# A change to a kernel

A Trainium2 kernel in Tile for eight cores. Each change is traced through the code before it is run; then its result is given, and at the end why.

## The reference

~~~python
import numpy as np
import jax
import jax.numpy as jnp
def _softmax(x, axis=-1):
    return jax.nn.softmax(x, axis=axis)
def _gelu(x):
    return jax.nn.gelu(x, approximate=True)
def _silu(x):
    return jax.nn.silu(x)
def _sigmoid(x):
    return jax.nn.sigmoid(x)
def _layernorm(x, axis=-1, eps=1e-05):
    m = jnp.mean(x, axis=axis, keepdims=True)
    v = jnp.var(x, axis=axis, keepdims=True)
    return (x - m) / jnp.sqrt(v + eps)
def _scatter_add(tgt, idx, src, axis=0):
    return tgt.at[idx].add(src)
def _segment_sum(src, seg, n):
    return jax.ops.segment_sum(src, seg, n)
kernel_name = 'mk_prb_d1_jaxref_r4_9d6eb3'
def setup_float32(seed: int=0):
    np.random.seed(seed)
    _w = jnp.asarray
    def _L0_attn_setup():
        import jax, jax.numpy as jnp
        import numpy as np
        N_HEAD = 16
        MA_K = 0.02
        LEAKY_SLOPE = 0.02
        NEG_INF = -1000000000.0
        def _heads(t, H):
            B, T, C = t.shape
            return t.reshape(B, T, H, C // H).transpose(0, 2, 1, 3)
        key = jax.random.key(0)
        k1, k2, k3, k4 = jax.random.split(key, 4)
        B, T, C = (2, 512, 256)
        x = jax.random.normal(k1, (B, T, C), dtype=jnp.float32)
        s = 1.0 / np.sqrt(C)
        W_attn = jax.random.normal(k2, (C, 2 * C), dtype=jnp.float32) * s
        W_k2 = jax.random.normal(k3, (C, C), dtype=jnp.float32) * s
        W_proj = jax.random.normal(k4, (C, C), dtype=jnp.float32) * s
        return {'x': x, 'W_attn': W_attn, 'W_k2': W_k2, 'W_proj': W_proj}
    _L0_attn_in = _L0_attn_setup()
    def _L0_ffn_setup():
        import jax, jax.numpy as jnp
        import numpy as np
        DIM = 256
        def _reference_tuple_inner(x, W_r, W_k, W_v, mu_r, mu_k):
            B, T, C = x.shape
            x_prev = jnp.concatenate([jnp.zeros((B, 1, C), x.dtype), x[:, :-1, :]], axis=1)
            xr = mu_r * x + (1.0 - mu_r) * x_prev
            xk = mu_k * x + (1.0 - mu_k) * x_prev
            r = jax.nn.sigmoid(jnp.einsum('btc,dc->btd', xr, W_r))
            k = jnp.einsum('btc,dc->btd', xk, W_k)
            k_act = jnp.square(jax.nn.relu(k))
            out = r * jnp.einsum('btc,dc->btd', k_act, W_v)
            new_state = x[:, -1, :]
            return (out, new_state)
        key = jax.random.key(0)
        ks = jax.random.split(key, 6)
        B, T, C = (8, 512, DIM)
        x = jax.random.normal(ks[0], (B, T, C), dtype=jnp.float32)
        s = 1.0 / np.sqrt(C)
        W_r = jax.random.uniform(ks[1], (C, C), jnp.float32, -s, s)
        W_k = jax.random.uniform(ks[2], (C, C), jnp.float32, -s, s)
        W_v = jax.random.uniform(ks[3], (C, C), jnp.float32, -s, s)
        mu_r = jax.random.uniform(ks[4], (C,), jnp.float32)
        mu_k = jax.random.uniform(ks[5], (C,), jnp.float32)
        return {'x': x, 'W_r': W_r, 'W_k': W_k, 'W_v': W_v, 'mu_r': mu_r, 'mu_k': mu_k}
    _L0_ffn_in = _L0_ffn_setup()
    _d = {'L0_attn_x': _L0_attn_in['x'], 'L0_attn_W_attn': _L0_attn_in['W_attn'], 'L0_attn_W_k2': _L0_attn_in['W_k2'], 'L0_attn_W_proj': _L0_attn_in['W_proj'], 'L0_ffn_W_r': _L0_ffn_in['W_r'], 'L0_ffn_W_k': _L0_ffn_in['W_k'], 'L0_ffn_W_v': _L0_ffn_in['W_v'], 'L0_ffn_mu_r': _L0_ffn_in['mu_r'], 'L0_ffn_mu_k': _L0_ffn_in['mu_k']}
    _x0 = _d['L0_attn_x']
    _d['L0_attn_x'] = jax.random.normal(jax.random.fold_in(jax.random.key(0), 1), (4, 2048, 256), dtype=_x0.dtype)
    del _x0
    return _d
def reference_float32(L0_attn_x, L0_attn_W_attn, L0_attn_W_k2, L0_attn_W_proj, L0_ffn_W_r, L0_ffn_W_k, L0_ffn_W_v, L0_ffn_mu_r, L0_ffn_mu_k):
    def _L0_attn_ref(x, W_attn, W_k2, W_proj):
        import jax, jax.numpy as jnp
        import numpy as np
        N_HEAD = 16
        MA_K = 0.02
        LEAKY_SLOPE = 0.02
        NEG_INF = -1000000000.0
        def _heads(t, H):
            B, T, C = t.shape
            return t.reshape(B, T, H, C // H).transpose(0, 2, 1, 3)
        B, T, C = x.shape
        H = N_HEAD
        d = C // H
        scale = 1.0 / jnp.sqrt(jnp.asarray(d, x.dtype))
        qk = x @ W_attn
        q, k = jnp.split(qk, 2, axis=-1)
        q = _heads(q, H)
        k = _heads(k, H)
        v = _heads(x, H)
        scores = jnp.einsum('bhtd,bhsd->bhts', q, k) * scale
        causal = jnp.tril(jnp.ones((T, T), dtype=bool))
        scores = jnp.where(causal, scores, NEG_INF)
        attn = jax.nn.softmax(scores, axis=-1)
        y = jnp.einsum('bhts,bhsd->bhtd', attn, v)
        e = v[:, :, 1:, :] - y[:, :, :-1, :]
        k2 = _heads(x[:, :-1, :] @ W_k2, H)
        q2 = q[:, :, 1:, :]
        qa = -jax.nn.leaky_relu(-q2 * scale, negative_slope=LEAKY_SLOPE)
        ka = jax.nn.sigmoid(MA_K * (k2 * scale))
        w = jnp.einsum('bhtd,bhsd->bhts', qa, ka)
        w = jnp.tril(w)
        y2 = jnp.einsum('bhts,bhsd->bhtd', w, e)
        y2 = jnp.concatenate([jnp.zeros_like(y2[:, :, :1, :]), y2], axis=2)
        def merge(t):
            return t.transpose(0, 2, 1, 3).reshape(B, T, C)
        return merge(y) @ W_proj + merge(y2) @ W_proj
    def _L0_ffn_ref(x, W_r, W_k, W_v, mu_r, mu_k):
        import jax, jax.numpy as jnp
        import numpy as np
        DIM = 256
        def _reference_tuple_inner(x, W_r, W_k, W_v, mu_r, mu_k):
            B, T, C = x.shape
            x_prev = jnp.concatenate([jnp.zeros((B, 1, C), x.dtype), x[:, :-1, :]], axis=1)
            xr = mu_r * x + (1.0 - mu_r) * x_prev
            xk = mu_k * x + (1.0 - mu_k) * x_prev
            r = jax.nn.sigmoid(jnp.einsum('btc,dc->btd', xr, W_r))
            k = jnp.einsum('btc,dc->btd', xk, W_k)
            k_act = jnp.square(jax.nn.relu(k))
            out = r * jnp.einsum('btc,dc->btd', k_act, W_v)
            new_state = x[:, -1, :]
            return (out, new_state)
        return _reference_tuple_inner(x, W_r, W_k, W_v, mu_r, mu_k)[0]
    x = L0_attn_x
    xn = _layernorm(x, axis=-1)
    x = x + _L0_attn_ref(xn, L0_attn_W_attn, L0_attn_W_k2, L0_attn_W_proj) + _L0_ffn_ref(xn, L0_ffn_W_r, L0_ffn_W_k, L0_ffn_W_v, L0_ffn_mu_r, L0_ffn_mu_k)
    return x
_drawn_inputs = setup_float32
def setup_float32(seed=0):
    import zlib
    import numpy as np
    out = dict(_drawn_inputs(seed))
    spreads = {}
    factors = {'L0_attn_W_k2': 64.0,
     'L0_ffn_W_r': 8.0,
     'L0_ffn_W_k': 8.0,
     'L0_ffn_W_v': 8.0,
     'L0_ffn_mu_r': 8.0,
     'L0_ffn_mu_k': 8.0,
     'L0_attn_W_attn': 8.0,
     'L0_attn_W_proj': 6.532}
    for name, (base, spread) in spreads.items():
        noise = np.random.default_rng([zlib.crc32(name.encode()), seed]).standard_normal(out[name].shape)
        drawn = base * np.exp(spread * noise) if base else spread * noise
        out[name] = jnp.asarray(drawn.astype(out[name].dtype))
    for name, factor in factors.items():
        out[name] = (out[name] * factor).astype(out[name].dtype)
    return out
def setup_inputs():
    return {k: jnp.asarray(v).astype(jnp.bfloat16) for k, v in setup_float32(0).items()}
def reference(**inputs):
    out = reference_float32(**{k: v.astype(jnp.float32) for k, v in inputs.items()})
    return jax.tree.map(lambda v: v.astype(jnp.bfloat16), out)
~~~

## The kernel

This version passes the check below. Parts that the changes do not touch are left out, as marked.

~~~python
import collections
import contextlib
import ml_dtypes
import numpy as np
from concourse import mybir
import concourse.bass as bass
from concourse.kernels.custom_comms.mesh import tile_mesh_allgather_device, tile_mesh_alltoall_device
AF = mybir.ActivationFunctionType
ALU = mybir.AluOpType
AX = mybir.AxisListType
BF = mybir.dt.bfloat16
F32 = mybir.dt.float32
RG = [list(range(8))]
NEG = -1.0e30
class Ring:
    def __init__(self, n=3):
        self.n, self.i, self.free, self.pend = n, 0, [0.0] * n, []
    def take(self):
        s = self.i % self.n
        self.i += 1
        self.pend.append(s)
        return s
    def at(self, d=0):
        return self.free[(self.i + d) % self.n]
    def done(self, t):
        for s in self.pend:
            self.free[s] = t
        self.pend = []
class Lane:
    def __init__(self):
        self.q = collections.deque()
        self.ready = 0.0
def input_shard_spec():
    return {}
def kernel(tc, ins, outs):
    nc = tc.nc
# ... lines 37 to 43 left out
    hf = pid % 2
    edge = np.ones((8, 16), np.float32)
    edge[0, 0:4] = 0.0
    edge_t = nc.inline_tensor(edge)
    bf = ml_dtypes.bfloat16
    r = np.arange(128)
    ident_t = nc.inline_tensor(np.eye(128, dtype=np.float32).astype(bf))
    pos = 32 * np.arange(4)[None, :, None] + (r % 32)[:, None, None]
    mlo_n = np.where(r[None, None, :] > pos, NEG, 0.0)
    mhi_n = np.where(r[None, None, :] < pos, NEG, 0.0)
    i32_n = ((r % 32)[:, None] == np.arange(32)[None, :]).astype(np.float32)
    mask_t = nc.inline_tensor(np.concatenate([mlo_n.reshape(128, 512), mhi_n.reshape(128, 512), i32_n], axis=1).astype(np.float32).astype(bf))
    kb_n = (r % 32 == 16).astype(np.float32)[:, None]
    sm_n = np.broadcast_to((r // 32)[:, None, None, None] == np.arange(4)[None, None, :, None], (128, 2, 4, 16)).reshape(128, 128)
    cf_t = nc.inline_tensor(np.concatenate([kb_n, sm_n.astype(np.float32)], axis=1).astype(np.float32))
    es = contextlib.ExitStack()
    with es:
        cst = es.enter_context(tc.sbuf_pool(name="cst", bufs=1))
        wk = es.enter_context(tc.sbuf_pool(name="wk", bufs=2))
        ptp = es.enter_context(tc.sbuf_pool(name="ptp", bufs=5))
        ps_m = es.enter_context(tc.psum_pool(name="ps_m", bufs=2))
        ps_e = es.enter_context(tc.psum_pool(name="ps_e", bufs=3))
        ps_v = es.enter_context(tc.psum_pool(name="ps_v", bufs=1))
        ring = Ring()
        def misc(shape, dt=F32):
            ring.take()
            return ps_e.tile(shape, dt, name="pe")
        xa = [cst.tile([128, 4, 256], BF, name=f"xa{k}") for k in range(4)]
        xv = [cst.tile([128, 4, 128], BF, name=f"xv{k}") for k in range(4)]
        wq_s = cst.tile([128, 2, 128], BF, name="wq_s")
        wk_s = cst.tile([128, 2, 128], BF, name="wk_s")
        wk2_s = cst.tile([128, 2, 128], BF, name="wk2_s")
        wp = cst.tile([128, 2, 256], BF, name="wp")
        def ld_x(k, eng):
            src = x[bass.ds(b, 1), 512 * k:512 * (k + 1), :].rearrange("o (i p) c -> p (o i) c", p=128)
            eng.dma_start(out=xa[k][:], in_=src)
        ident = cst.tile([128, 128], BF, name="ident")
        msk = cst.tile([128, 1056], BF, name="msk")
        cf = cst.tile([128, 129], F32, name="cf")
        ld_x(0, nc.sync)
        nc.sync.dma_start(out=ident[:], in_=ident_t[:, :])
        nc.sync.dma_start(out=cf[:], in_=cf_t[:, :])
        nc.scalar.dma_start(out=wk_s[:], in_=Wa[:, bass.ds(hf * 128 + 256, 128)].rearrange("(c p) n -> p c n", p=128))
        nc.scalar.dma_start(out=wq_s[:], in_=Wa[:, bass.ds(hf * 128, 128)].rearrange("(c p) n -> p c n", p=128))
        nc.scalar.dma_start(out=msk[:], in_=mask_t[:, :])
        nc.scalar.dma_start(out=wk2_s[:], in_=Wk2[:, bass.ds(hf * 128, 128)].rearrange("(c p) n -> p c n", p=128))
        for k in range(4):
# ... lines 91 to 96 left out
        for nm, W in (("r", Wr), ("k", Wk), ("v", Wv)):
            t = cst.tile([128, 2, 256], BF, name=f"wf_s{nm}")
            nc.sync.dma_start(out=t[:], in_=W[:, :].rearrange("(c p) n -> p c n", p=128))
            wf_s[nm] = t
        mu_s = cst.tile([128, 2, 2], BF, name="mu_s")
# ... lines 102 to 104 left out
        xo = cst.tile([128, 4, 2, 256], BF, name="xo")
# ... lines 106 to 108 left out
        xp = cst.tile([16, 256], BF, name="xp")
        nc.sync.dma_start(out=xp[0:4, :], in_=x[:, bass.ds((pid * 64 + 2047) % 2048, 1), :].rearrange("b o d -> (b o) d"))
        for k in range(1, 4):
            nc.sync.dma_start(out=xp[4 * k:4 * k + 4, :], in_=x[:, bass.ds(pid * 64 + (512 * k - 1), 1), :].rearrange("b o d -> (b o) d"))
        edge_s = cst.tile([16, 1], F32, name="edge_s")
        with nc.allow_non_contiguous_dma(reason="small"):
            nc.sync.dma_start(out=edge_s[:], in_=edge_t[bass.ds(pid, 1), :].rearrange("o p -> p o"))
        i32 = msk[:, 1024:1056]
        def mlo(g, q):
            return msk[32 * g:32 * g + 32, 128 * q:128 * q + 128]
        def mhi(g, q):
            return msk[32 * g:32 * g + 32, 512 + 128 * q:640 + 128 * q]
        kbias = cf[:, 0:1]
        smask = cf[:, 1:129]
        pads = {}
        for name in ("wkp", "wqp", "wk2p"):
            pads[name] = cst.tile([128, 2, 8, 32], BF, name=name)
            nc.vector.memset(pads[name][:], 0.0)
        wqp, wkp, wk2p = pads["wqp"], pads["wkp"], pads["wk2p"]
        def padw(dst, src):
            nc.vector.tensor_copy(dst[:, :, :, 0:16], src[:].rearrange("p c (h d) -> p c h d", d=16))
        mpad = cst.tile([128, 2, 8, 128], BF, name="mpad")
        nc.vector.memset(mpad[:], 0.0)
        phalf = cst.tile([128, 16], F32, name="phalf")
        nc.vector.memset(phalf[:], -0.5)
        vaug = [cst.tile([128, 4 * 8 * 17 + 32 - 17], BF, name=f"vaug{k}") for k in range(4)]
        for k in range(4):
            nc.gpsimd.memset(vaug[k][:, 16:544:17], 1.0)
            nc.gpsimd.memset(vaug[k][:, 544:], 0.0)
        vsh = cst.tile([128, 16, 128], BF, name="vsh")
        nc.gpsimd.memset(vsh[:, 15, :], 0.0)
        sbd = cst.tile([128, 4, 128], BF, name="sbd")
        qbd = [[cst.tile([128, 4, 512], BF, name=f"qbd{G}_{z}") for z in range(2)] for G in range(2)]
        for G in range(2):
            nc.gpsimd.memset(qbd[G][0][:], 0.0)
        ebt = [cst.tile([128, 128], BF, name=f"eb{i}") for i in range(2)]
        def late_memsets():
            for G in range(2):
                nc.gpsimd.memset(qbd[G][1][:], 0.0)
        def stats(src, n, parts, name):
            st = wk.tile([parts, n, 6], F32, name=name + "st")
            mv = cst.tile([parts, n, 2], F32, name=name + "mv")
            for i in range(n):
                nc.vector.bn_stats(st[:, i, :], src[:, i, :])
            for i in range(n):
                nc.vector.bn_aggr(mv[:, i, :], st[:, i, :])
            rs = cst.tile([parts, n], F32, name=name + "rs")
            nc.vector.tensor_scalar(rs[:], mv[:, :, 1], 1e-5, None, op0=ALU.add)
            nc.gpsimd.tensor_tensor(rs[:], rs[:], phalf[0:parts, 0:n], op=ALU.pow)
            return mv, rs
        xnT = [cst.tile([128, 2, 512], BF, name=f"xnT{k}") for k in range(4)]
        qT = [[cst.tile([128, 512], BF, name=f"qT{G}_{k}") for k in range(4)] for G in range(2)]
        qa = [[cst.tile([128, 512], BF, name=f"qa{G}_{k}") for k in range(4)] for G in range(2)]
        kT = [[cst.tile([128, 512], BF, name=f"kT{G}_{k}") for k in range(4)] for G in range(2)]
        kaT = [[cst.tile([128, 512], BF, name=f"kaT{G}_{k}") for k in range(4)] for G in range(2)]
        kat = [cst.tile([128, 4, 256], BF, name=f"kat{k}") for k in range(4)]
        vc = cst.tile([128, 16, 128], BF, name="vc")
        def prologue(k):
            mv, rs = stats(xa[k], 4, 128, f"ln{k}")
            if k == 0:
                padw(wkp, wk_s)
                padw(wqp, wq_s)
            xn = wk.tile([128, 4, 256], BF, name="xn")
            for i in range(4):
                nc.vector.tensor_scalar(xn[:, i, :], xa[k][:, i, :], mv[:, i, 0:1], rs[:, i:i + 1], op0=ALU.subtract, op1=ALU.mult)
                nc.gpsimd.tensor_scalar(vc[:, 4 * k + i, :], xv[k][:, i, :], mv[:, i, 0:1], rs[:, i:i + 1], op0=ALU.subtract, op1=ALU.mult)
            nc.gpsimd.tensor_copy(vaug[k][:, 0:544].rearrange("p (i h d) -> p i h d", i=4, h=8)[:, :, :, 0:16], vc[:, 4 * k:4 * k + 4, :].rearrange("p i (h d) -> p i h d", d=16))
            yield
            for c in range(2):
                tp = misc([128, 512], BF)
                for i in range(4):
                    nc.tensor.transpose(tp[:, 128 * i:128 * i + 128], xn[:, i, 128 * c:128 * c + 128], ident[:])
                if k == 0 and c == 0:
                    nc.vector.tensor_copy(xnT[k][:, c, :], tp[:])
                else:
                    nc.scalar.copy(xnT[k][:, c, :], tp[:])
                yield
            def proj(w, G):
                pq = misc([128, 512], F32)
                for c in range(2):
                    nc.tensor.matmul(pq[:], w[:, c, 4 * G:4 * G + 4, :].rearrange("p h d -> p (h d)"), xnT[k][:, c, :], start=(c == 0), stop=(c == 1))
                return pq
            for G in range(2):
                pk = proj(wkp, G)
                nc.scalar.activation(kT[G][k][:], pk[:], AF.Identity, bias=kbias)
                yield
                pq = proj(wqp, G)
                if k == 0:
                    nc.vector.tensor_copy(qT[G][k][:], pq[:])
                else:
                    nc.scalar.copy(qT[G][k][:], pq[:])
                nc.scalar.activation(qa[G][k][:], pq[:], AF.Relu, scale=-0.245)
                ql = wk.tile([128, 512], BF, name="ql")
                nc.gpsimd.tensor_scalar(ql[:], qT[G][k][:], -0.005, 0.0, op0=ALU.mult, op1=ALU.add)
                nc.gpsimd.tensor_tensor(qa[G][k][:], qa[G][k][:], ql[:], op=ALU.add)
                yield
        def prologue2(k):
            for G in range(2):
                pk = misc([128, 512], F32)
                for c in range(2):
                    nc.tensor.matmul(pk[:], wk2p[:, c, 4 * G:4 * G + 4, :].rearrange("p h d -> p (h d)"), xnT[k][:, c, :], start=(c == 0), stop=(c == 1))
                nc.scalar.activation(kaT[G][k][:], pk[:], AF.Tanh, scale=0.0025)
                nc.gpsimd.tensor_scalar(kaT[G][k][:], kaT[G][k][:], 0.5, 0.5, op0=ALU.mult, op1=ALU.add)
                yield
            for i2 in range(2):
                pk = misc([128, 2, 256], F32)
                for ii in range(2):
                    i = 2 * i2 + ii
                    for c in range(2):
                        nc.tensor.matmul(pk[:, ii, :], xnT[k][:, c, 128 * i:128 * i + 128], wk2p[:, c, :, :].rearrange("p h d -> p (h d)"), start=(c == 0), stop=(c == 1))
                nc.scalar.activation(kat[k][:, 2 * i2:2 * i2 + 2, :], pk[:], AF.Tanh, scale=0.0025)
                nc.gpsimd.tensor_scalar(kat[k][:, 2 * i2:2 * i2 + 2, :], kat[k][:, 2 * i2:2 * i2 + 2, :], 0.5, 0.5, op0=ALU.mult, op1=ALU.add)
                yield
        ysb = [cst.tile([128, 4, 128], BF, name=f"ysb{k}") for k in range(4)]
        def max_items(a, n, G):
            items = []
            for i in range(a, a + n):
                k, ii = i // 4, i % 4
                L = 128 * (i + 1)
                nch = (L + 511) // 512
                mpt = wk.tile([128, 4, 4], F32, name="mpt", bufs=4)
                for c in range(nch):
                    w = min(512, L - 512 * c)
                    for gp in range(2):
                        def pe(i=i, k=k, ii=ii, c=c, w=w, gp=gp, last=(c == nch - 1)):
                            pm = ps_m.tile([128, 2, 512], F32, name="pm")
                            for g2 in range(2):
                                g = 2 * gp + g2
                                nc.tensor.matmul(pm[:, g2, 0:w], qT[G][k][32 * g:32 * g + 32, 128 * ii:128 * ii + 128], kT[G][c][32 * g:32 * g + 32, 0:w], start=True, stop=True)
                            if last:
                                for q in range(4):
                                    for g2 in range(2):
                                        g = 2 * gp + g2
                                        nc.tensor.matmul(pm[:, g2, w - 128 + 32 * q:w - 96 + 32 * q], mhi(g, q), i32[32 * g:32 * g + 32, :], start=False, stop=True, skip_group_check=True)
                            return pm
                        def dve(pm, i=i, c=c, w=w, gp=gp, mpt=mpt, nch=nch):
                            nc.vector.tensor_reduce(mpt[:, 2 * gp:2 * gp + 2, c], pm[:, :, 0:w], axis=AX.X, op=ALU.max)
                            if c == nch - 1 and gp == 1:
                                dst = mpad[:, G, i % 8, :].rearrange("p (g z) -> p g z", z=32)[:, :, 16]
                                nc.vector.tensor_reduce(dst, mpt[:, :, 0:nch], axis=AX.X, op=ALU.max, negate=True)
                        items.append((gp, pe, dve, 85 + 2.08 * w, w))
            return items
        def qaug(a, n, G):
            k, o = a // 4, 128 * (a % 4)
            pq = misc([128, 128 * n], F32)
            for c in range(2):
                nc.tensor.matmul(pq[:], wqp[:, c, 4 * G:4 * G + 4, :].rearrange("p h d -> p (h d)"), xnT[k][:, c, o:o + 128 * n], start=(c == 0), stop=(c == 1))
            for ii in range(n):
                nc.tensor.matmul(pq[:, 128 * ii:128 * ii + 128], mpad[:, G, (a + ii) % 8, :], ident[:], start=False, stop=True, skip_group_check=True)
            qg = wk.tile([128, 512], BF, name="qg", bufs=3)
            nc.scalar.copy(qg[:, 0:128 * n], pq[:])
            return qg
        class ExpUnit:
            def __init__(self, a, n, G):
                self.a, self.n, self.G = a, n, G
                self.pv = None
                self.qg = None
                self.first = True
                segs = [(j, 0, n) for j in range(a)] + [(a + d, d, n - d) for d in range(n)]
                if n == 4:
                    segs[-2], segs[-1] = segs[-1], segs[-2]
                self.items = []
                cur, w = [], 0
                for (j, d, m) in segs:
                    if w + m > 4:
                        self.items.append(cur)
                        cur, w = [], 0
                    cur.append((j, d, m, w))
                    w += m
                self.items.append(cur)
                self.todo = [(st, gp) for st in range(len(self.items)) for gp in range(2)]
                self.left = len(self.todo)
                self.pts = {}
            def width(self, st):
                return 128 * sum(m for _, _, m, _ in self.items[st])
            def pick(self, gp):
                st = self.todo[0][0]
                for it in self.todo[0:2]:
                    if it[0] == st and it[1] != gp:
                        self.todo.remove(it)
                        return it
                return self.todo.pop(0)
            def kw(self, j, g):
                return kT[self.G][j // 4][32 * g:32 * g + 32, 128 * (j % 4):128 * (j % 4) + 128]
            def pe(self, st, gp):
                gs = (2 * gp, 2 * gp + 1)
                out = []
                for g in gs:
                    ring.take()
                    out.append(ps_e.tile([128, 512], F32, name="pe"))
                for p, g in zip(out, gs):
                    q = self.qg[32 * g:32 * g + 32, :]
                    for n, (j, d, m, w) in enumerate(self.items[st]):
                        nc.tensor.matmul(p[:, 128 * w:128 * (w + m)], self.kw(j, g), q[:, 128 * d:128 * (d + m)], start=(n == 0), stop=True, skip_group_check=n > 0)
                for (j, d, m, w) in self.items[st]:
                    if j >= self.a:
                        for q in range(4):
                            for p, g in zip(out, gs):
                                o = 128 * w + 32 * q
                                nc.tensor.matmul(p[:, o:o + 32], mlo(g, q), i32[32 * g:32 * g + 32, :], start=False, stop=True, skip_group_check=True)
                return out
            def act(self, st, gp, ps):
                if st not in self.pts:
                    self.pts[st] = ptp.tile([128, 4, 512], BF, name="pt")
                w = self.width(st)
                for g2 in range(2):
                    nc.scalar.activation(self.pts[st][:, 2 * gp + g2, 0:w], ps[g2][:, 0:w], AF.Exp, scale=0.25)
            def pvmm(self, st, gp):
                a, n, G, pt = self.a, self.n, self.G, self.pts[st]
                if self.pv is None:
                    self.pv = ps_v.tile([128, n, 4, 32], F32, name="pv")
                for g in (2 * gp, 2 * gp + 1):
                    for (j, d, m, w) in self.items[st]:
                        for ii in range(d, d + m):
                            o = 128 * (w + ii - d)
                            c = 17 * (8 * (j % 4) + 4 * G + g)
                            nc.tensor.matmul(self.pv[:, ii, g, :], pt[:, g, o:o + 128], vaug[j // 4][:, c:c + 32], start=self.first, stop=True, skip_group_check=True)
                            self.first = False
                self.left -= 1
                if self.left == 0:
                    k, o = a // 4, a % 4
                    rl = wk.tile([128, 4, 4, 1], F32, name="rl")
                    nc.vector.reciprocal(rl[:, 0:n], self.pv[:, :, :, 16:17])
                    nc.vector.tensor_tensor(ysb[k][:, o:o + n, 64 * G:64 * G + 64].rearrange("p i (g d) -> p i g d", d=16), self.pv[:, :, :, 0:16], rl[:, 0:n].to_broadcast([128, n, 4, 16]), op=ALU.mult)
                    return True
                return False
        sacc = [cst.tile([128, 128], F32, name=f"sacc{i}") for i in range(2)]
        zT = [cst.tile([128, 512], BF, name=f"zT{k}") for k in range(4)]
        ztok = [cst.tile([128, 4, 128], BF, name=f"ztok{z}") for z in range(2)]
        linw = {}
        def lin(i):
            k, ii = i // 4, i % 4
            while "v" not in done or ("p2", k) not in done:
                yield 0, 0, 0, 1000
            if ii == 0:
                for G in range(2):
                    for g in range(4):
                        nc.gpsimd.tensor_copy(qbd[G][k % 2][32 * g:32 * g + 32, g, :], qa[G][k][32 * g:32 * g + 32, :])
                yield 0, 0, 0, 5000 if k == 0 else 0
            eb = ebt[i % 2]
            nc.gpsimd.tensor_tensor(eb[:], ysb[k][:, ii, :], vsh[:, i, :], op=ALU.subtract)
            wts = []
            for G in range(2):
                pw = misc([128, 4, 128], F32)
                nc.tensor.matmul(pw[:], kaT[G][k][:, 128 * ii:128 * ii + 128], qbd[G][k % 2][:, :, 128 * ii:128 * ii + 128], start=True, stop=True)
                wt = wk.tile([128, 4, 128], BF, name="wt", bufs=4)
                nc.scalar.copy(wt[:], pw[:])
                nc.gpsimd.affine_select(out=wt[:], in_=wt[:], compare_op=ALU.is_ge, fill=0.0, base=-1, pattern=[[0, 4], [1, 128]], channel_multiplier=-1)
                wts.append(wt)
                yield 260, 478, 0, 0
            if i < 15:
                pst = misc([128, 2, 64], F32)
                for G in range(2):
                    nc.tensor.matmul(pst[:, G, :], kat[k][:, ii, 128 * G:128 * G + 128], eb[:, 64 * G:64 * G + 64], start=(G == 0), stop=True, skip_group_check=True)
                sa = sacc[i % 2]
                if i == 0:
                    nc.scalar.copy(sa[:], pst[:].rearrange("p g d -> p (g d)"))
                else:
                    sd = wk.tile([128, 128], F32, name="sd")
                    nc.scalar.copy(sd[:], pst[:].rearrange("p g d -> p (g d)"))
                    nc.gpsimd.tensor_tensor(sa[:], sd[:], sacc[(i - 1) % 2][:], op=ALU.add)
                nc.gpsimd.tensor_tensor(sbd[:, i % 4, :], sa[:], smask, op=ALU.mult)
            linw[i] = (eb, wts)
            yield 120, 160, 0, 400
            if i % 2 == 1 or i >= 14:
                for i2 in ((i - 1, i) if i % 2 == 1 else ()):
                    lin_z(i2)
                    yield 450, 160, 0, 0
                if i % 4 == 3:
                    tp = misc([128, 512], BF)
                    for i2 in range(4):
                        nc.tensor.transpose(tp[:, 128 * i2:128 * i2 + 128], ztok[k % 2][:, i2, :], ident[:])
                    nc.scalar.copy(zT[k][:], tp[:])
                    fin = Lane()
# ... lines 383 to 385 left out
        def lin_z(i):
            k, ii = i // 4, i % 4
            eb, wts = linw.pop(i)
            pz = misc([128, 128], F32)
            nc.tensor.matmul(pz[:], ident[:], ysb[k][:, ii, :], start=True, stop=True)
            if i > 0:
                for G in range(2):
                    nc.tensor.matmul(pz[:, 64 * G:64 * G + 64], qa[G][k][:, 128 * ii:128 * ii + 128], sbd[:, (i - 1) % 4, 64 * G:64 * G + 64], start=False, stop=True, skip_group_check=True)
            for h in range(8):
                nc.tensor.matmul(pz[:, 16 * h:16 * h + 16], wts[h // 4][:, h % 4, :], eb[:, 16 * h:16 * h + 16], start=False, stop=True, skip_group_check=True)
            nc.scalar.copy(ztok[k % 2][:, ii, :], pz[:])
        R = cst.tile([128, 8, 256], F32, name="R")
        def ffn():
            mu_f = cst.tile([128, 2, 2], F32, name="mu_f")
            mu1 = cst.tile([128, 2, 2], F32, name="mu1")
# ... lines 401 to 403 left out
            for nm in ("r", "k", "v"):
# ... lines 405 to 408 left out
                if nm == "v":
                    t = cst.tile([128, 2, 256], BF, name="wvT")
                    nc.scalar.mul(t[:], tp[:], 0.5)
                    wT["v"] = t
                else:
                    z = 0 if nm == "r" else 1
                    a = cst.tile([128, 2, 2, 256], BF, name=f"w{nm}T")
# ... lines 416 to 424 left out
            xof_n = cst.tile([128, 8, 256], BF, name="xof_n")
            for i in range(8):
                nc.vector.tensor_scalar(xof_n[:, i, :], xof[:, i, :], mv[:, i, 0:1], rs[:, i:i + 1], op0=ALU.subtract, op1=ALU.mult)
            xp_n = cst.tile([16, 256], BF, name="xp_n")
            nc.vector.tensor_scalar(xp_n[:], xp[:], mvp[:, 0, 0:1], rsp[:, 0:1], op0=ALU.subtract, op1=ALU.mult)
            xT = cst.tile([128, 2, 16, 64], BF, name="xT")
            xpT = cst.tile([128, 2, 16, 64], BF, name="xpT")
# ... lines 432 to 443 left out
            kact = cst.tile([128, 2, 1024], BF, name="kact")
            for dd in range(2):
                for q in range(2):
# ... lines 447 to 452 left out
                    rk = wk.tile([128, 512], BF, name="rk")
# ... lines 454 to 456 left out
            for i2 in range(4):
# ... lines 458 to 465 left out
                th = wk.tile([128, 2, 256], F32, name="th", bufs=1)
# ... lines 467 to 476 left out
        zr = [cst.tile([128, 8, 64], BF, name=f"zr{k}") for k in range(4)]
        osb = [cst.tile([128, 2, 256], BF, name=f"osb{k}") for k in range(4)]
        every = [wk.tile([128, 8, 512], BF, name="every", bufs=1) for k in range(4)]
# ... lines 480 to 501 left out
        units = [(a, 4, G) for a in (0, 4, 8) for G in range(2)] + [(a, 2, G) for a in (12, 14) for G in range(2)]
        done = set()
        pro, linl, ffnl = Lane(), Lane(), Lane()
        lanes = [pro, linl, ffnl]
        def task(gen, tag):
            for c in gen:
                yield c
            done.add(tag)
        def vshift():
            nc.gpsimd.dma_start(out=vsh[0:127, :, :], in_=vc[1:128, :, :])
            nc.gpsimd.dma_start(out=vsh[127:128, 0:15, :], in_=vc[0:1, 1:16, :])
            padw(wk2p, wk2_s)
            late_memsets()
            yield 0, 0, 150, 0
        SEM = 190.0
        GHZ = 1.95
# ... lines 518 to 523 left out
        m = M()
        def row_mm(g, cols, wait):
            t = max(m.pe, m.rg[g], wait)
            if not m.row:
                t = max(t, max(m.rg)) + 109
                m.row = True
            m.pe = t
            m.rg[g] = t + cols / GHZ
            return m.rg[g]
        def full_mm(dur, wait):
            t = max(m.pe, max(m.rg), wait) + (109 if m.row else 0)
            m.row = False
            m.pe = t + dur
            m.rg = [m.pe] * 4
            return m.pe
        def step(lane):
            while lane.q:
                w = ring.at()
                try:
                    c = next(lane.q[0])
                except StopIteration:
                    lane.q.popleft()
                    continue
                if c is None:
                    c = (430, 478, 0, 0)
                pe, act, dve, dly = c
                if pe:
                    e = full_mm(pe, w + SEM)
                else:
                    e = m.pe
                fin = e + SEM
                if act:
                    m.act = max(m.act, e + SEM) + act
                    fin = m.act
                if dve:
                    m.dve = max(m.dve, e + SEM) + dve
                    fin = max(fin, m.dve)
                ring.done(fin)
                lane.ready = fin + SEM + dly
                return True
            return False
        with tc.manual_schedule(engines={mybir.EngineType.PE, mybir.EngineType.Activation, mybir.EngineType.DVE}):
            for _ in prologue(0):
                pass
            ring.done(0.0)
            for k in range(1, 4):
                pro.q.append(task(prologue(k), ("p", k)))
            pro.q.append(task(vshift(), "v"))
            for k in range(4):
                pro.q.append(task(prologue2(k), ("p2", k)))
            ffnl.q.append(task(ffn(), "ffn"))
            ui = 0
            maxq = collections.deque()
            expq = collections.deque(ExpUnit(a, n, G) for a, n, G in units)
            maxdone = {}
            cur = None
            pvq = collections.deque()
            while True:
                lanes = [l for l in lanes if l.q or l in (pro, linl)]
                if not (ui < len(units) or maxq or expq or cur or pvq or any(l.q for l in lanes)):
                    break
                if not maxq and ui < len(units):
                    a, n, G = units[ui]
                    if a % 4 == 0 and G == 0 and a > 0:
                        while ("p", a // 4) not in done:
                            step(pro)
                    its = max_items(a, n, G)
                    for z, it in enumerate(its):
                        maxq.append((it, (a, G) if z == len(its) - 1 else None))
                    ui += 1
                if cur is None and expq and expq[0].qg is not None:
                    cur = expq.popleft()
                cand = []
                now = m.pe
                if maxq:
                    w = max(now, m.pm[m.pmi] + SEM)
                    if not m.row:
                        w = max(w, max(m.rg)) + 109
                    cand.append((w - now - 0.5 * max(0.0, now + 1300 - m.dve), "max"))
                if cur is not None:
                    w = max(now, ring.at(0) + SEM, ring.at(1) + SEM - 250, cur.rdy)
                    if not m.row:
                        w = max(w, max(m.rg)) + 109
                    cand.append((w - now - 0.5 * max(0.0, now + 1300 - m.act), "exp"))
                for u in ([] if cur is None else []) + list(expq)[0:1]:
                    r = maxdone.get((u.a, u.G))
                    if u.qg is None and r is not None:
                        w = max(now, max(m.rg), ring.at(0) + SEM, r) + (109 if m.row else 0)
                        cand.append((w - now - 500, "qaug"))
                if pvq:
                    w = max(now, max(m.rg), pvq[0][0]) + (109 if m.row else 0)
                    np_ = len(pvq)
                    cand.append((w - now + 300 - 150 * np_ - (2000 if np_ >= 7 else 0), "pv"))
                for z, l in enumerate(lanes):
                    if not l.q:
                        continue
                    w = max(now, max(m.rg), ring.at(0) + SEM, l.ready) + (109 if m.row else 0)
                    back = max(0.0, m.act - now - 900) + (250 if l is ffnl else 150)
                    cand.append((w - now + back - 60 * len(l.q), z))
                cost, what = min(cand, key=lambda c: c[0])
                if what == "max":
                    it, tag = maxq.popleft()
                    pm = it[1]()
                    gp, w = it[0], it[4]
                    e = 0.0
                    for g in (2 * gp, 2 * gp + 1):
                        e = max(e, row_mm(g, w + 60, m.pm[m.pmi] + SEM))
                    it[2](pm)
                    m.dve = max(m.dve, e + SEM) + it[3]
                    m.pm[m.pmi] = m.dve
                    m.pmi ^= 1
                    lastgp = gp
                    if tag:
                        maxdone[tag] = m.dve + 300
                elif what == "exp":
                    st, gp = cur.pick(lastgp)
                    f = [ring.at(0), ring.at(1)]
                    ps = cur.pe(st, gp)
                    w = cur.width(st)
                    sl = list(ring.pend)
                    ring.pend = []
                    for z in range(2):
                        e = row_mm(2 * gp + z, w + (130 if st * 4 >= cur.a else 0), f[z] + SEM)
                        m.act = max(m.act, e + SEM) + 51 + 0.833 * w
                        ring.free[sl[z]] = m.act
                    cur.act(st, gp, ps)
                    pvq.append((m.act + SEM, cur, (st, gp)))
                    if not cur.todo:
                        cur = None
                elif what == "qaug":
                    u = expq[0]
                    w = ring.at()
                    u.qg = qaug(u.a, u.n, u.G)
                    e = full_mm(500, w + SEM)
                    m.act = max(m.act, e + SEM) + 51 + 107 * u.n
                    ring.done(m.act)
                    u.rdy = m.act + SEM
                elif what == "pv":
                    for _ in range(2):
                        if not pvq or pvq[0][0] > m.pe + 300:
                            if _:
                                break
# ... lines 666 to 676 left out
~~~

## The check

Each version is built for the chip and then run in the instruction-level simulator with its race detector on. The run must end, and the outputs must be finite and agree with the reference within bounds. A version can fail by a data race, a semaphore race, a deadlock, NaN or inf, wrong values, a read of memory that it has not written, or a refusal by the build. The simulator fills memory that was never written with NaN and refuses most reads of bytes that still belong to an earlier tile. Tile gives a tile its slot at its first write; tiles of one tag take their slots in the order in which the code first writes them, while other ready work may be reordered; a deadlock over slots is found when the kernel is built. The race detector takes semaphore waits and drains, with what follows from them, as order. Queue order serves between TensorE's matmuls and transposes, except in the row-tile case below; on another engine it does not order a compute instruction's write after an earlier compute instruction's read, whatever the distance. It also counts as data races, when nothing orders them, two engines on one PSUM bank and 32-partition quadrant, reads included; two matmuls from different row tiles of one tiling mode into one bank and quadrant; and two Pool instructions in which different Q7 cores both read or both write the same 16 partitions, the cores being counted from each operand's start partition. A wait on an engine's compute instruction covers its earlier compute instructions. Most reads of SBUF or PSUM bytes last written under another tensor's name are refused, padding included.

## Change 1, to the kernel above

~~~diff
--- before.py
+++ after.py
@@ -50,9 +50,9 @@
     ident_t = nc.inline_tensor(np.eye(128, dtype=np.float32).astype(bf))
     pos = 32 * np.arange(4)[None, :, None] + (r % 32)[:, None, None]
     mlo_n = np.where(r[None, None, :] > pos, NEG, 0.0)
-    mhi_n = np.where(r[None, None, :] < pos, NEG, 0.0)
+    mfull_n = np.where(r[None, :] > r[:, None], NEG, 0.0)
     i32_n = ((r % 32)[:, None] == np.arange(32)[None, :]).astype(np.float32)
-    mask_t = nc.inline_tensor(np.concatenate([mlo_n.reshape(128, 512), mhi_n.reshape(128, 512), i32_n], axis=1).astype(np.float32).astype(bf))
+    mask_t = nc.inline_tensor(np.concatenate([mlo_n.reshape(128, 512), mfull_n, i32_n], axis=1).astype(np.float32).astype(bf))
     kb_n = (r % 32 == 16).astype(np.float32)[:, None]
     sm_n = np.broadcast_to((r // 32)[:, None, None, None] == np.arange(4)[None, None, :, None], (128, 2, 4, 16)).reshape(128, 128)
     cf_t = nc.inline_tensor(np.concatenate([kb_n, sm_n.astype(np.float32)], axis=1).astype(np.float32))
@@ -78,7 +78,7 @@
             src = x[bass.ds(b, 1), 512 * k:512 * (k + 1), :].rearrange("o (i p) c -> p (o i) c", p=128)
             eng.dma_start(out=xa[k][:], in_=src)
         ident = cst.tile([128, 128], BF, name="ident")
-        msk = cst.tile([128, 1056], BF, name="msk")
+        msk = cst.tile([128, 672], BF, name="msk")
         cf = cst.tile([128, 129], F32, name="cf")
         ld_x(0, nc.sync)
         nc.sync.dma_start(out=ident[:], in_=ident_t[:, :])
@@ -113,11 +113,10 @@
         edge_s = cst.tile([16, 1], F32, name="edge_s")
         with nc.allow_non_contiguous_dma(reason="small"):
             nc.sync.dma_start(out=edge_s[:], in_=edge_t[bass.ds(pid, 1), :].rearrange("o p -> p o"))
-        i32 = msk[:, 1024:1056]
+        i32 = msk[:, 640:672]
+        mfull = msk[:, 512:640]
         def mlo(g, q):
             return msk[32 * g:32 * g + 32, 128 * q:128 * q + 128]
-        def mhi(g, q):
-            return msk[32 * g:32 * g + 32, 512 + 128 * q:640 + 128 * q]
         kbias = cf[:, 0:1]
         smask = cf[:, 1:129]
         pads = {}
@@ -138,13 +137,14 @@
         vsh = cst.tile([128, 16, 128], BF, name="vsh")
         nc.gpsimd.memset(vsh[:, 15, :], 0.0)
         sbd = cst.tile([128, 4, 128], BF, name="sbd")
-        qbd = [[cst.tile([128, 4, 512], BF, name=f"qbd{G}_{z}") for z in range(2)] for G in range(2)]
+        qbd = [cst.tile([128, 4, 512], BF, name=f"qbd{G}") for G in range(2)]
+        qbm = [cst.tile([128, 4, 512], BF, name=f"qbm{G}") for G in range(2)]
         for G in range(2):
-            nc.gpsimd.memset(qbd[G][0][:], 0.0)
+            nc.gpsimd.memset(qbm[G][:], 0.0)
         ebt = [cst.tile([128, 128], BF, name=f"eb{i}") for i in range(2)]
         def late_memsets():
             for G in range(2):
-                nc.gpsimd.memset(qbd[G][1][:], 0.0)
+                nc.gpsimd.memset(qbd[G][:], 0.0)
         def stats(src, n, parts, name):
             st = wk.tile([parts, n, 6], F32, name=name + "st")
             mv = cst.tile([parts, n, 2], F32, name=name + "mv")
@@ -220,6 +220,14 @@
                 nc.gpsimd.tensor_scalar(kat[k][:, 2 * i2:2 * i2 + 2, :], kat[k][:, 2 * i2:2 * i2 + 2, :], 0.5, 0.5, op0=ALU.mult, op1=ALU.add)
                 yield
         ysb = [cst.tile([128, 4, 128], BF, name=f"ysb{k}") for k in range(4)]
+        qbmd = set()
+        def fill_qbm(k, G):
+            if (k, G) in qbmd:
+                return
+            qbmd.add((k, G))
+            eng = nc.vector if k == 0 else nc.gpsimd
+            for g in range(4):
+                eng.tensor_copy(qbm[G][32 * g:32 * g + 32, g, :], qT[G][k][32 * g:32 * g + 32, :])
         def max_items(a, n, G):
             items = []
             for i in range(a, a + n):
@@ -229,24 +237,23 @@
                 mpt = wk.tile([128, 4, 4], F32, name="mpt", bufs=4)
                 for c in range(nch):
                     w = min(512, L - 512 * c)
-                    for gp in range(2):
-                        def pe(i=i, k=k, ii=ii, c=c, w=w, gp=gp, last=(c == nch - 1)):
-                            pm = ps_m.tile([128, 2, 512], F32, name="pm")
-                            for g2 in range(2):
-                                g = 2 * gp + g2
-                                nc.tensor.matmul(pm[:, g2, 0:w], qT[G][k][32 * g:32 * g + 32, 128 * ii:128 * ii + 128], kT[G][c][32 * g:32 * g + 32, 0:w], start=True, stop=True)
+                    hs = [range(4)] if w <= 256 else [range(0, 2), range(2, 4)]
+                    for gs in hs:
+                        last = c == nch - 1
+                        def pe(k=k, ii=ii, c=c, w=w, gs=gs, last=last):
+                            pm = ps_m.tile([128, len(gs), 1024 // len(gs)], F32, name="pm")
+                            for n2, g in enumerate(gs):
+                                nc.tensor.matmul(pm[:, n2, 0:w], qbm[G][:, g, 128 * ii:128 * ii + 128], kT[G][c][:, 0:w], start=(len(gs) == 2 or n2 % 2 == 0), stop=True, skip_group_check=True)
                             if last:
-                                for q in range(4):
-                                    for g2 in range(2):
-                                        g = 2 * gp + g2
-                                        nc.tensor.matmul(pm[:, g2, w - 128 + 32 * q:w - 96 + 32 * q], mhi(g, q), i32[32 * g:32 * g + 32, :], start=False, stop=True, skip_group_check=True)
+                                for n2, g in enumerate(gs):
+                                    nc.tensor.matmul(pm[:, n2, w - 128:w], ident[:], mfull, start=False, stop=True, skip_group_check=True)
                             return pm
-                        def dve(pm, i=i, c=c, w=w, gp=gp, mpt=mpt, nch=nch):
-                            nc.vector.tensor_reduce(mpt[:, 2 * gp:2 * gp + 2, c], pm[:, :, 0:w], axis=AX.X, op=ALU.max)
-                            if c == nch - 1 and gp == 1:
+                        def dve(pm, i=i, c=c, w=w, gs=gs, mpt=mpt, nch=nch, last=last):
+                            nc.vector.tensor_reduce(mpt[:, gs[0]:gs[-1] + 1, c], pm[:, :, 0:w], axis=AX.X, op=ALU.max)
+                            if last and gs[-1] == 3:
                                 dst = mpad[:, G, i % 8, :].rearrange("p (g z) -> p g z", z=32)[:, :, 16]
                                 nc.vector.tensor_reduce(dst, mpt[:, :, 0:nch], axis=AX.X, op=ALU.max, negate=True)
-                        items.append((gp, pe, dve, 85 + 2.08 * w, w))
+                        items.append((gs, pe, dve, 85 + 1.042 * w * len(gs), len(gs) * (w + 128 * last)))
             return items
         def qaug(a, n, G):
             k, o = a // 4, 128 * (a % 4)
@@ -343,14 +350,14 @@
             if ii == 0:
                 for G in range(2):
                     for g in range(4):
-                        nc.gpsimd.tensor_copy(qbd[G][k % 2][32 * g:32 * g + 32, g, :], qa[G][k][32 * g:32 * g + 32, :])
+                        nc.gpsimd.tensor_copy(qbd[G][32 * g:32 * g + 32, g, :], qa[G][k][32 * g:32 * g + 32, :])
                 yield 0, 0, 0, 5000 if k == 0 else 0
             eb = ebt[i % 2]
             nc.gpsimd.tensor_tensor(eb[:], ysb[k][:, ii, :], vsh[:, i, :], op=ALU.subtract)
             wts = []
             for G in range(2):
                 pw = misc([128, 4, 128], F32)
-                nc.tensor.matmul(pw[:], kaT[G][k][:, 128 * ii:128 * ii + 128], qbd[G][k % 2][:, :, 128 * ii:128 * ii + 128], start=True, stop=True)
+                nc.tensor.matmul(pw[:], kaT[G][k][:, 128 * ii:128 * ii + 128], qbd[G][:, :, 128 * ii:128 * ii + 128], start=True, stop=True)
                 wt = wk.tile([128, 4, 128], BF, name="wt", bufs=4)
                 nc.scalar.copy(wt[:], pw[:])
                 nc.gpsimd.affine_select(out=wt[:], in_=wt[:], compare_op=ALU.is_ge, fill=0.0, base=-1, pattern=[[0, 4], [1, 128]], channel_multiplier=-1)
@@ -559,9 +566,11 @@
                     m.dve = max(m.dve, e + SEM) + dve
                     fin = max(fin, m.dve)
                 ring.done(fin)
-                lane.ready = fin + SEM + dly
+                lane.ready = fin + SEM + dly if pe or act or dve else max(lane.ready, e) + dly
                 return True
             return False
+        done.add(("p", 0))
+        turns = 0
         with tc.manual_schedule(engines={mybir.EngineType.PE, mybir.EngineType.Activation, mybir.EngineType.DVE}):
             for _ in prologue(0):
                 pass
@@ -587,18 +596,21 @@
                     if a % 4 == 0 and G == 0 and a > 0:
                         while ("p", a // 4) not in done:
                             step(pro)
+                    fill_qbm(a // 4, G)
                     its = max_items(a, n, G)
+                    if ui + 1 < len(units) and ("p", units[ui + 1][0] // 4) in done:
+                        fill_qbm(units[ui + 1][0] // 4, units[ui + 1][2])
                     for z, it in enumerate(its):
                         maxq.append((it, (a, G) if z == len(its) - 1 else None))
                     ui += 1
                 if cur is None and expq and expq[0].qg is not None:
                     cur = expq.popleft()
                 cand = []
+                turns += 1
+                assert turns < 5000
                 now = m.pe
                 if maxq:
-                    w = max(now, m.pm[m.pmi] + SEM)
-                    if not m.row:
-                        w = max(w, max(m.rg)) + 109
+                    w = max(now, max(m.rg), m.pm[m.pmi] + SEM) + (109 if m.row else 0)
                     cand.append((w - now - 0.5 * max(0.0, now + 1300 - m.dve), "max"))
                 if cur is not None:
                     w = max(now, ring.at(0) + SEM, ring.at(1) + SEM - 250, cur.rdy)
@@ -618,25 +630,21 @@
                     if not l.q:
                         continue
                     w = max(now, max(m.rg), ring.at(0) + SEM, l.ready) + (109 if m.row else 0)
-                    back = max(0.0, m.act - now - 900) + (250 if l is ffnl else 150)
-                    cand.append((w - now + back - 60 * len(l.q), z))
+                    back = max(0.0, m.act - now - 1500) + (250 if l is ffnl else 0 if l is pro else 100) - (80 * len(l.q) if l is linl else 0)
+                    cand.append((w - now + back, z))
                 cost, what = min(cand, key=lambda c: c[0])
                 if what == "max":
                     it, tag = maxq.popleft()
                     pm = it[1]()
-                    gp, w = it[0], it[4]
-                    e = 0.0
-                    for g in (2 * gp, 2 * gp + 1):
-                        e = max(e, row_mm(g, w + 60, m.pm[m.pmi] + SEM))
+                    e = full_mm(it[4] / GHZ, m.pm[m.pmi] + SEM)
                     it[2](pm)
                     m.dve = max(m.dve, e + SEM) + it[3]
                     m.pm[m.pmi] = m.dve
                     m.pmi ^= 1
-                    lastgp = gp
                     if tag:
                         maxdone[tag] = m.dve + 300
                 elif what == "exp":
-                    st, gp = cur.pick(lastgp)
+                    st, gp = cur.pick(None)
                     f = [ring.at(0), ring.at(1)]
                     ps = cur.pe(st, gp)
                     w = cur.width(st)
~~~

### Trace

1. The hunks, in order.
   - Constants: `mhi_n` (128x512) becomes `mfull_n` (128x128); `msk` goes from 1056 to 672 columns; `i32` moves to 640:672 and `mfull` to 512:640.
   - Buffers: `qbd[G][z]` becomes one `qbd[G]`; new `qbm[G]` is zeroed early by Pool, and `qbd` by `late_memsets`.
   - `fill_qbm`: new copies from `qT` to `qbm`, on DVE for k=0 and on Pool otherwise.
   - `max_items`: row-tiled products become K=128 products over `qbm`, with `pm` of shape [128,2,512] or [128,4,256] in tag `pm`; the mask becomes `ident` by `mfull`.
   - `lin`: `qbd[G]` without k%2.
   - Trace-time scheduler: lane ready times, costs, `done.add(("p", 0))`, `fill_qbm` calls, `turns`, `pick(None)`.

2. Do the mask columns agree? The concatenation gives 512+128+32 = 672, equal to `msk`. `mlo(g, q)` ends at 512, `mfull` takes 512:640 and `i32` 640:672. The printed uses of `mhi` are all removed.

3. Does the new mask mean the same? `matmul(pm[:, n2, w - 128:w], ident[:], mfull, start=False, ...)` adds ident.T @ mfull, so row t gets NEG in column s where s > t. The rows of `pm` are queries (stationary `qbm[:, g, 128*ii:...]`) and its columns are keys, so future keys are masked. The last chunk ends at L=128(i+1), so its last 128 columns are the diagonal block. NEG times the zeros of `ident` is finite.

4. Does K=128 mix heads? `qbm[G]` is memset to zero everywhere, and the fill writes rows 32g..32g+31 of plane g only. Other heads' rows of `kT` meet zeros. All 128 rows of `kT` are written by the Identity activation, whose padded rows come from zeroed `wkp`; row 16 holds the bias 1, while that row of `qT` is 0 because `wqp` is padded with zeros. The product is therefore the same dot product as before.

5. PSUM, by hand. For i=0: w=128, `hs=[range(4)]`, `pm` is [128,4,256] F32, 4 KiB, two banks. g=0 is at bytes 0..511 with start=True; g=1 is at bytes 1024..1535 of the same bank with start=False. Is g=1 added to old data? The Trainium skill's PSUM page says that a starting matmul clears the bits of the whole bank over the quadrants it writes, and that a later one without the flag overwrites where the bit is clear. All 128 partitions are covered and g=1's columns are disjoint, so g=1 overwrites. g=2 opens the second bank and g=3 follows it. The masks come after all four products and meet set bits, so they add. For i=2, w=384: two groups, each g in its own bank, each with start=True. For i=9: L=1280 gives w=512, 512, 256, hence 2+2+1 items. For i=15: four chunks of 512, eight items. Each output fits one bank.

6. Does the reduction see unwritten columns? It reads `pm[:, :, 0:w]`, exactly what was written. `mpt[:, gs[0]:gs[-1] + 1, c]` gets all four g for each c, either at once or as 0:2 and 2:4. The last reduction runs when `last and gs[-1] == 3`, after every c of that i. `G` is the argument of `max_items`; the other loop values that vary are bound as defaults.

7. PSUM space and slots: tag `pm` keeps 4 KiB in both shapes, two buffers are 4 banks, with 3 of `ps_e` and 1 of `ps_v`: eight. Each `pm` is first written in `pe` and freed by its own `dve`, which the loop issues directly after. Could a max matmul collide with a row-tiled exp matmul? They use separate pools, so separate banks. SBUF: four 4 KiB planes before, four now, and `msk` is smaller.

8. Is `qbm[G]` overwritten while its readers are not yet issued? The units alternate G: U0=(0,4,0), U1=(0,4,1), U2=(4,4,0), and so on to U6=(12,2,0), U7=(12,2,1), U8=(14,2,0), U9=(14,2,1). At ui=0, `fill_qbm(0,0)` then `fill_qbm(0,1)` run. At ui=1 `maxq` is empty, so all U0 matmuls are issued; the early fill of U2 writes `qbm[0]`, which U1 does not use. At ui=6 U7's fill targets `qbm[1]`, last read by U5, already issued. For U8 and U9 the pair (3, G) is in `qbmd`, so nothing is rewritten and the content is still k=3. Every write is therefore traced after the old readers, and Tile supplies the waits.

9. Is `qT[G][k]` written before the fill? An early fill is guarded by `("p", ...) in done`; for a>0 and G=0 the `while` loop steps `pro` first, and G=1 follows the same k. For k=0, `prologue(0)` runs whole before the loop, which justifies `done.add(("p", 0))`.

10. Q7 cores. The Pool fill of `qbm[32g:...]` uses cores 0 and 1, while the early memset used cores 2g and 2g+1 there. Are they ordered? The k=0 copies on DVE wait for the memset, the U0/U1 matmuls wait for DVE, and the k=1 Pool fills wait for those matmuls as write-after-read. Later fills use the same cores for the same rows. That closes.

11. Pool reads of `qT`: `gpsimd.tensor_scalar(ql[:], qT[G][k][:], ...)` reads rows 32.. with cores 2 and up, while the fill reads them with cores 0 and 1. Is there an order? The next traced Pool op, `tensor_tensor(qa, qa, ql)`, needs `ql`, so it carries a wait on that read; what follows it on the Pool queue is ordered. Pool is not manually scheduled, so a fill could in principle slip between the two. The fill is traced after the whole of `prologue(k)` and waits for old `qbm` readers, and Relu follows the `qT` copy at once on ScalarE. A slip is improbable but not excluded.

12. `qbd`, single-buffered. `lin` waits for "v", so `late_memsets` is traced before the first fill; that write after write between different cores is a tracked dependency on the same tile, for which Tile makes the wait. The k=1 fill is traced after the k=0 `pw` matmuls, as the printed part of the lane is sequential. `lin` is partly left out; where its generators are queued is unseen.

13. Legality: DVE copies have input and output on the same 32 rows; Pool touches SBUF only; the matmul operands are bf16 with N at most 512.

14. Does the changed greedy order let `mpad` slot i%8 be rewritten before `qaug` reads it? U4 writes slots 0..3 of G=0, which U0's `qaug` reads; U6 writes 4 and 5, read by U2's. By the model's own numbers, U0 to U3 cost DVE about 38 us, while U2's `qaug` needs only U0's exp finished and U1 taken, roughly 5 us of exp plus lane work on ScalarE, and carries a 500 bonus. A reversal would need ScalarE far behind DVE; it looks remote.

15. Can the loop stall or reach `assert turns < 5000`? There are 144 max items, 144 exp items and at most 144 pv turns, plus some hundred lane steps. A blocked `lin` yields `0, 0, 0, 1000`, and the new rule raises `ready` by at least 1000 each time, so other candidates win. `pick(None)` returns the first entry; `lastgp` has no printed reader left.

16. Weighing: no certain fault was found. The riskiest new access is the four-plane `pm` with start=False on odd planes, closed by the bank-wide clear of the even plane's start. What remains is the read pair of step 11 and the `mpad` order of step 14, both unlikely. The forecast is a pass.

Verdict before the run: it passes the check (chance of passing: 77 in 100).

### Result

The version passed the check.

## Why change 1 passed

A near version produced NaN or inf:

~~~text
concourse.bass_interp.WorkerFailure: Worker process crashed during simulation: 1 (exit code 1), 2 (exit code 1), 3 (exit code 1), 4 (exit code 1), 5 (exit code 1), 6 (exit code 1), 7 (exit code 1), 8 (exit code 1)
Worker 1 raised bass_rust.NonfiniteError: dt.float32@pe_484_set:[[512, 128], [1, 512]]_acted has 641 nonfinite elements, 0.97808837890625%
(The other workers' errors are in this exception's `raised`, and on stderr.)
~~~

From that version to this one:

~~~diff
--- before.py
+++ after.py
@@ -244,5 +244,5 @@
                             pm = ps_m.tile([128, len(gs), 1024 // len(gs)], F32, name="pm")
                             for n2, g in enumerate(gs):
-                                nc.tensor.matmul(pm[:, n2, 0:w], qbm[G][:, g, 128 * ii:128 * ii + 128], kT[G][c][:, 0:w], start=True, stop=True)
+                                nc.tensor.matmul(pm[:, n2, 0:w], qbm[G][:, g, 128 * ii:128 * ii + 128], kT[G][c][:, 0:w], start=(len(gs) == 2 or n2 % 2 == 0), stop=True, skip_group_check=True)
                             if last:
                                 for n2, g in enumerate(gs):
~~~

The easiest place to break is the four-plane `pm` used when `w <= 256`. Shape [128, 4, 256] in F32 puts 1 KiB per plane, so planes 0 and 1 share one 2 KiB bank and planes 2 and 3 the next. The deciding rule is on the Trainium skill's PSUM page: a starting matmul clears the written-bits, not the data, of the whole bank over the quadrants it writes, and a later non-starting matmul overwrites where the bit is clear.

`start=(len(gs) == 2 or n2 % 2 == 0)` starts each bank once. The odd plane then overwrites cleared columns and sets their bits, and every `mfull` matmul adds.

The near version had `start=True` on every plane. The odd plane's start cleared the even plane's bits, so the even plane's `mfull` matmul replaced its last 128 columns of scores by 0 or NEG. At i=0 that is the whole plane, and the row maximum becomes 0. The message shows 641 of 128 x 512 = 65536 values, 0.978 %, nonfinite in a `pe` tile after an activation. Likely this is `AF.Exp` overflowing on scores whose maximum was not subtracted; the message names no matmul. In the original kernel `pm` was [128, 2, 512], one bank per plane, which protected the same `start=True`.

On a chip. No chip run of this version is shown, and a pass in the simulator leaves that open.

The trace in hindsight. Step 5 decided it: it found the two planes in one bank and closed the question with the bank-wide clear.

Step 14 is false in "U0 to U3 cost DVE about 38 us". With `85 + 1.042 * w * len(gs)`, U0 comes to about 5.8 us and U2 to about 15.1 us, so the four come to about 41.8 us. The larger figure only widens the margin. Its "needs only U0's exp finished and U1 taken" also leaves out U2's own max: `r = maxdone.get((u.a, u.G))` must not be None. Those items lie within U0 to U3, and U6, which rewrites slots 4 and 5, is taken only after the max items of U5, so the argument about order stands.

The 144 max items and 144 exp items of step 15 recount correctly. Steps 11 and 14 ended on likelihood. The pass settles both for the schedule that was built and simulated: no race over the `qT` reads, and no harmful `mpad` reuse. Step 12 rested partly on left-out lines of `lin`.

To carry over. When a PSUM tile is reshaped so that two accumulation groups share a 2 KiB bank over the same quadrants, and a non-starting matmul must still add to the earlier group after the later group's first matmul, check that only the first matmul into that bank starts.
